# Diagonal state-space convolution followed by a quantized gated feed-forward layer

A Trainium2 kernel in raw Bass, and a series of changes to it. Each change is traced through the code, then its result is given.

The kernel builds convolution kernels and state tables in a setup phase, then runs over 32 groups of four channels as a software pipeline. Iteration `i` convolves group `i`, prepares the states of group `i + 1`, runs the gate and up products of group `i - 1` and the down product of group `i - 2`. The PE does matmuls and transposes, the scalar engine makes high parts and `Silu`, the pool engine makes low parts, the vector engine masks, scales and quantizes, and the sync queue loads and stores. SBUF and PSUM buffers are fixed and several names share the same bytes. Only explicit semaphores order the engines, with awaited counts that grow by a fixed stride per group.

## The inputs

The reference program's inputs, by name, type and shape:

~~~text
x: float32 [32, 128, 2048]
itok_B_78_3631: int32 [32]
L0_cond_log_dt: float32 [128]
L0_cond_C: float32 [128, 64, 2]
L0_cond_log_A_real: float32 [128, 64]
L0_cond_A_imag: float32 [128, 64]
L0_cond_D: float32 [128]
L0_ffn_w_gate: float32 [1024, 2048]
L0_ffn_s_wgate: float32 [1024]
L0_ffn_w_up: float32 [1024, 2048]
L0_ffn_s_wup: float32 [1024]
L0_ffn_w_down: float32 [2048, 1024]
L0_ffn_s_wdown: float32 [2048]
L0_ffn_inv_gate: float32 [2048]
L0_ffn_inv_up: float32 [2048]
L0_ffn_inv_inter: float32 [1024]
~~~

## The kernel

This version passes the check below. Parts that the changes do not touch are left out, as marked.

~~~python
import math
import concourse.bass as bass
from concourse import mybir
from contextlib import ExitStack
F32 = mybir.dt.float32
BF16 = mybir.dt.bfloat16
F16 = mybir.dt.float16
I32 = mybir.dt.int32
U8 = mybir.dt.uint8
ALU = mybir.AluOpType
ACT = mybir.ActivationFunctionType
AX = mybir.AxisListType
B, H, L = 32, 128, 2048
INNER = 1024
P = 128
NB = L // P
CPG = P // B
GROUPS = H // CPG
COLS = NB * B
MODES = 64
SUPER = 2 * P
STATES = L // SUPER - 1
SCOLS = STATES * B
STEPS = 3
SPLITS = ((0, 6), (1, 5), (2, 4), (4, 7))
KIN = INNER // P
QMAX = 127.0
ROUND = 1.5 * 2.0 ** 23
KSCALE = 128.0
LIMIT = 10.0
IN_STEPS = 9
PAD = P
KROW = PAD + SUPER
NPOW = 11
LOG_C, NC_E = 5, 32
NC_F = SUPER // NC_E
ROUND_H = 512 // NC_E
K_ROUNDS = H // ROUND_H
GROW_H = 90
FIRST_H = 2 * CPG
W_P1, W_P2, W_LAM, W_E1, W_E2, W_ALL = 0, 5, 10, 16, 24, 32
TWO_PI = 2.0 * math.pi
C1 = 6.28125
C2 = 0.0019350051879882812
C3 = TWO_PI - C1 - C2
LN2_HI = 0.693359375
LN2_LO = math.log(2.0) - LN2_HI
def program(nc, x_tok, x_conv, lens, log_dt, c_ri, log_ar, a_im, d_row, w_gate, s_gate, w_up, s_up,
            w_down, s_down, inv_gate, inv_up, inv_inter, out):
    ctx = ExitStack()
    with ctx:
        def sb(name, shape, dt):
            return ctx.enter_context(nc.sbuf_tensor(name, shape, dt))
        def ps(name, shape, dt):
            return ctx.enter_context(nc.psum_tensor(name, shape, dt))
        def sem(name):
            return ctx.enter_context(nc.semaphore(name))
        kpad = nc.dram_tensor("kpad", (H, 2, KROW), F16, kind="Internal")
        z_dram = nc.dram_tensor("z_dram", (P, H * NC_E), F32, kind="Internal")
        e_dram = nc.dram_tensor("e_dram", (P, H * 2 * NC_F), F32, kind="Internal")
        lam_dram = nc.dram_tensor("lam_dram", (P, GROUPS, 2 * 2 * STEPS * CPG), F16, kind="Internal")
# ... lines 62 to 103 left out
        hup = xs[:, 0, INNER:L]
        hb = xs[:, 0, INNER:INNER + INNER // 2].bitcast(BF16)
        qi = xs[:, 0, INNER + INNER // 2:L].bitcast(BF16)
        xsi = hgate
        qiT = tab_t[:, 0:2, :, :].rearrange("p a b c -> p (a b c)").bitcast(BF16).rearrange("p (k t) -> p k t", t=P)
        halfpi = sb("halfpi", [P, 1], F32)
        room = wd[:, :, :].rearrange("p a b -> p (a b)").bitcast(F32)
        z_all = room.rearrange("p (f h c) -> p f h c", f=2, h=H)
        grow_t = xs[:, :, :].rearrange("p f (h c) -> p f h c", h=H)
        grow_s = inv_gu[:, 1, :].rearrange("p (f h c) -> p f h c", f=2, h=H)
        win = xs[:, :, :].rearrange("p f l -> p (f l)").rearrange("p (w k n) -> p w k n", k=2, n=MODES)
        win_f = xo[:, 0:L // 2].rearrange("p (w k n) -> p w k n", k=2, n=MODES)
        z32 = xo[:, L // 2:L].rearrange("p (a r n) -> p a r n", r=2, n=MODES)
        e_all = inv_gu[:, 0, :].rearrange("p (h e a) -> p h e a", e=2, a=NC_F)
        zb = sw_d[:, 0:2 * (NPOW + 1) * MODES].rearrange("p (k r n) -> p k r n", r=2, n=MODES)
        nz = NPOW * MODES
        qf = q[:, :, :].rearrange("p a b -> p (a b)").bitcast(F32)
        qTf = qT[:, :, :, :].rearrange("p a b c -> p (a b c)").bitcast(F32)
        pw_x, pw_t = qf[:, 0:nz], qf[:, nz:2 * nz]
# ... lines 123 to 159 left out
        w_in = sem("w_in")
        wd_in = sem("wd_in")
        id_step = sem("id_step")
        iota_set = sem("iota_set")
        zero_set = sem("zero_set")
        zero_out = sem("zero_out")
        prep = sem("prep")
        dt_ready = sem("dt_ready")
        angle = sem("angle")
        abs_ready = sem("abs_ready")
        sin_done = sem("sin_done")
        zb_ready = sem("zb_ready")
        g_ready = sem("g_ready")
        m_ready = sem("m_ready")
        m_root = sem("m_root")
        r_ready = sem("r_ready")
        cplx = sem("cplx")
        wp_ready = sem("wp_ready")
        wf_raw = sem("wf_raw")
# ... lines 179 to 245 left out
        block = ctx.enter_context(nc.Block())
        def is_int(i):
            return isinstance(i, int)
        def parts(i):
            if not is_int(i):
                return True, True, True, True
            return i < GROUPS, i + 1 < GROUPS, 1 <= i <= GROUPS, i >= 2
        def iterations(engine, one):
            for i in range(3):
                one(i)
            with engine.Fori(3, GROUPS - 1) as i:
                one(i)
            for i in range(GROUPS - 1, GROUPS + 2):
                one(i)
        def grow(engine, then, ready, hs):
            m = hs.stop - hs.start
            for k in range(LOG_C):
                n = 2 ** k
                lo, hi = slice(0, n), slice(n, 2 * n)
                room = grow_s if k < LOG_C - 1 else grow_t
                p1 = zt_p[:, k, hs].unsqueeze(2).to_broadcast([P, m, n])
                p2 = zt_p[:, LOG_C + k, hs].unsqueeze(2).to_broadcast([P, m, n])
                if k == LOG_C - 1:
                    engine.wait_ge(turned, 10)
                for f in range(2):
                    engine.tensor_tensor(out=z_all[:, f, hs, hi], in0=z_all[:, f, hs, lo], in1=p1, op=ALU.mult)
                    last = engine.tensor_tensor(out=room[:, f, hs, lo], in0=z_all[:, 1 - f, hs, lo], in1=p2,
                                                op=ALU.mult)
                then(last)
                engine.tensor_tensor(out=z_all[:, 0, hs, hi], in0=z_all[:, 0, hs, hi], in1=room[:, 0, hs, lo],
                                     op=ALU.add)
                last = engine.tensor_tensor(out=z_all[:, 1, hs, hi], in0=z_all[:, 1, hs, hi], in1=room[:, 1, hs, lo],
                                            op=ALU.subtract)
                if k < LOG_C - 1:
                    then(last)
            last.then_inc(ready, 1)
        def entry(k):
            at = W_LAM + k
            return turn_ps[at // 4][:, P * (at % 4):P * (at % 4) + P].rearrange("p (g c) -> p g c", c=CPG)
        @block.sync
        def _(sp):
# ... lines 287 to 293 left out
            sp.dma_start(kp[:, :, 0:PAD], zero).then_inc(zero_out, 16)
            sp.wait_ge(lam16_ready, 2)
            sp.dma_start(ld, lam16).then_inc(lam_out, 16)
            sp.wait_ge(we_ready, 1)
            sp.wait_ge(wf_ready, 1)
            for row, src in ((inv_i, inv_inter), (sw_g, s_gate), (sw_u, s_up), (sw_d, s_down)):
                sp.dma_start(row[:, :], src.partition_broadcast(P)).then_inc(tab_in, 16)
            sp.wait_ge(moved_e, 4)
            sp.dma_start(ed, e_all.rearrange("p h e a -> p (h e a)")).then_inc(e_out, 16)
            sp.wait_ge(z_ready, 2)
            za = z_all[:, 0, :, :].rearrange("p h c -> p (h c)")
            sp.dma_start(zd[:, 0:FIRST_H * NC_E], za[:, 0:FIRST_H * NC_E]).then_inc(z_out, 16)
            sp.wait_ge(mask_ready, 1)
            def load_x(g, c):
                if not (is_int(g) and g == 0 and c == 0):
                    if c == 0:
                        sp.wait_ge(u_lo, CPG * g - 1)
                    elif c == 2:
                        sp.wait_ge(u_lo, CPG * g + 1)
                    elif not (is_int(g) and g < 2):
                        sp.wait_ge(qT_done, 4 * g - 6)
                    elif g == 1:
                        sp.wait_ge(u_lo, CPG)
                sp.dma_start(x_at[c], x_conv[CPG * g + c, :, :]).then_inc(x_in[c], 16)
            def load_t(g):
                sp.dma_start(tab_t[:, :, :, :].rearrange("p a b c -> p (a b) c"),
                             bass.AP(kpad, 1 + g * (CPG * 2 * KROW), [[1, P], [KROW, 2 * CPG], [1, SUPER]])
                             ).then_inc(tt_in, 16)
            def load_z(g):
                for rows, f, p0 in ((slice(0, P), 0, 0), (slice(0, 64), 1, 64), (slice(64, P), 1, 0)):
                    sp.dma_start(zs[rows, f, :, :].rearrange("p h c -> p (h c)"),
                                 bass.AP(z_dram, g * (CPG * NC_E) + p0 * H * NC_E,
                                         [[H * NC_E, rows.stop - rows.start], [1, CPG * NC_E]])).then_inc(zs_in, 16)
                sp.dma_start(es[:, :, :, :].rearrange("p h e a -> p (h e a)"),
                             bass.AP(e_dram, g * (CPG * 2 * NC_F), [[2 * H * NC_F, P], [1, CPG * 2 * NC_F]])
                             ).then_inc(zs_in, 16)
            def load_lam(g):
                sp.dma_start(lam_s[:, :, :, :, :].rearrange("p a b c d -> p (a b c d)"), ld[:, g, :]).then_inc(ls_in, 16)
            def one(i):
                conv, state, gu, down = parts(i)
                if down:
                    if not (is_int(i) and i == 2):
                        sp.wait_ge(o_out, 16 * (i - 2))
                    sp.dma_start(xo[:, :], x_tok[i - 2, :, :]).then_inc(xo_in, 16)
                if state:
                    load_x(i + 1, 0)
                    load_x(i + 1, 1)
                    load_x(i + 1, 3)
                    load_x(i + 1, 2)
                    if down:
                        sp.wait_ge(dn_done, 4 * (i - 2) + 4)
                    else:
                        sp.wait_ge(conv_done, CPG * i + 4)
                    load_t(i + 1)
                    if not (is_int(i) and i + 2 >= GROUPS):
                        sp.wait_ge(d_step, 2 * (i + 2))
                        load_z(i + 2)
                        sp.wait_ge(lam_ready, 2 * STEPS * (i + 2))
                        load_lam(i + 2)
                if down:
                    sp.wait_ge(o_ready, 4 * (i - 2) + 4)
                    sp.dma_start(out[i - 2, :, :], xo[:, :]).then_inc(o_out, 16)
            for c in (0, 1, 3):
                load_x(0, c)
            sp.wait_ge(lam_out, 16)
            load_lam(0)
            sp.wait_ge(z_out, 16)
            sp.wait_ge(e_out, 16)
            sp.wait_ge(zs_in, 64)
            for row, src in ((inv_gu[:, 0, :], inv_gate), (inv_gu[:, 1, :], inv_up)):
                sp.dma_start(row, src.partition_broadcast(P)).then_inc(tab_in, 16)
            for t in range(0, K_ROUNDS, 2):
                sp.wait_ge(k_hi, t + 2)
                sp.wait_ge(k_lo, t + 2)
                rows = slice(ROUND_H * t, ROUND_H * t + 2 * ROUND_H)
                for g in range(2):
                    sp.dma_start(kp[rows, g, PAD:KROW].rearrange("h (a c) -> a h c", c=NC_E),
                                 k_st[0:NC_F, g, rows, :]).then_inc(k_out[min(t, 1)], 16)
            sp.wait_ge(k_out[0], 32)
            sp.wait_ge(zero_out, 16)
            load_t(0)
            load_x(0, 2)
            sp.dma_start(zd[:, FIRST_H * NC_E:H * NC_E], za[:, FIRST_H * NC_E:H * NC_E]).then_inc(z_rest, 16)
            sp.wait_ge(d_step, 2)
            load_z(1)
            sp.wait_ge(lam_ready, 2 * STEPS)
            load_lam(1)
            sp.wait_ge(z_rest, 16)
            sp.wait_ge(k_out[1], 32 * (K_ROUNDS // 2 - 1))
            for i in range(3):
                one(i)
            with sp.Fori(3, GROUPS - 2) as i:
                one(i)
            for i in range(GROUPS - 2, GROUPS + 2):
                one(i)
            sp.wait_ge(o_out, 16 * GROUPS)
        @block.gpsimd
        def _(pool):
# ... lines 392 to 407 left out
            def turn(ins):
                step[0] += 1
                ins.then_inc(angle, 1)
                pool.wait_ge(angle, step[0])
# ... lines 412 to 423 left out
            for k in range(0, NB, 4):
                for w, src in ((wg, w_gate), (wu, w_up)):
                    pool.dma_start(w[:, k:k + 4, :], src[k:k + 4, :, :].rearrange("k p n -> p k n")).then_inc(w_in, 16)
            parts_done = [0]
            def turn_c(ins):
                parts_done[0] += 1
                ins.then_inc(cplx, 1)
                pool.wait_ge(cplx, parts_done[0])
            def product(dst_r, dst_i, a_r, a_i, b_r, b_i, m):
                t0, t1, t2, t3 = (t[:, 0:m, :] for t in t_pool)
                pool.tensor_tensor(out=t0, in0=a_r, in1=b_r, op=ALU.mult)
                pool.tensor_tensor(out=t1, in0=a_i, in1=b_i, op=ALU.mult)
                pool.tensor_tensor(out=t2, in0=a_r, in1=b_i, op=ALU.mult)
                turn_c(pool.tensor_tensor(out=t3, in0=a_i, in1=b_r, op=ALU.mult))
                pool.tensor_tensor(out=dst_r, in0=t0, in1=t1, op=ALU.subtract)
                turn_c(pool.tensor_tensor(out=dst_i, in0=t2, in1=t3, op=ALU.add))
# ... lines 440 to 459 left out
            def make_d(g, first):
                pool.wait_ge(zs_in, 64 * g + 64)
                if not first:
                    pool.wait_ge(s_done, CPG * g)
                for f, dst in ((0, d32), (1, d32b)):
                    if f and not first:
                        pool.wait_ge(step_done, STEPS * g)
                    pool.tensor_tensor(out=dst, in0=zs[:, f, :, :].unsqueeze(2).to_broadcast([P, CPG, NC_F, NC_E]),
                                       in1=es[:, :, f, :].unsqueeze(3).to_broadcast([P, CPG, NC_F, NC_E]),
# ... lines 469 to 471 left out
            def low_part(g, c):
                pool.wait_ge(u_hi, CPG * g + c + 1)
                pool.tensor_tensor(out=u[:, c, 1, :], in0=x_at[c], in1=u[:, c, 0, :], op=ALU.subtract).then_inc(u_lo, 1)
            def rotation(g, j, v):
                if j == 0 and v == 0:
                    pool.wait_ge(ls_in, 16 * g + 16)
                    pool.wait_ge(d_ready, g + 1)
                pool.tensor_tensor(
                    out=lam[:, v, j, :, :, :].rearrange("p c f n -> p (c f) n"),
                    in0=i64[:, :].unsqueeze(1).to_broadcast([P, 2 * CPG, MODES]),
                    in1=lam_s[:, v, j, :, :].rearrange("p c f -> p (c f)").unsqueeze(2).to_broadcast(
                        [P, 2 * CPG, MODES]), op=ALU.mult).then_inc(lam_ready, 1)
            def low_c(g):
                pool.wait_ge(c_hi, g + 1)
                pool.tensor_tensor(out=tab_c[:, :, 1, :], in0=d32.rearrange("p h a c -> p h (a c)"),
                                   in1=tab_c[:, :, 0, :], op=ALU.subtract).then_inc(c_lo, 1)
# ... lines 488 to 506 left out
            pool.wait_ge(z_rest, 16)
            pool.wait_ge(k_done, K_ROUNDS)
            for k in range(0, KIN, 2):
                pool.dma_start(wd[:, k:k + 2, :], w_down[k:k + 2, :, :].rearrange("k p n -> p k n")).then_inc(wd_in, 16)
            with pool.Fori(1, GROUPS) as g:
                group(g)
        @block.scalar
        def _(act):
            act.wait_ge(id_step, 10)
            act.wait_ge(angle, 14)
            act.activation(pw_m, pw_a, ACT.Abs).then_inc(abs_ready, 1)
            act.activation(pw_w, pw_a, ACT.Sin).then_inc(sin_done, 1)
            act.wait_ge(abs_ready, 1)
            act.activation(pw_m, pw_m, ACT.Sin, scale=-1.0, bias=halfpi[:, 0:1]).then_inc(sin_done, 1)
            for t in range(3):
                act.wait_ge(turned, t + 1)
                n = min(4, W_LAM - 4 * t)
                act.activation(zt_p[:, 4 * t:4 * t + n, :], turn_ps[t][:, 0:P * n].rearrange("p (w h) -> p w h", h=H),
                               ACT.Copy).then_inc(moved_p, 1)
            for n in range(2):
                act.wait_ge(m_ready, n + 1)
                act.activation(sm[11 + n], sm[10], ACT.Sqrt).then_inc(m_root, 1)
                if n == 0:
                    act.wait_ge(turned, 4)
                    for k in range(2 * STEPS):
                        last = act.activation(lam_parts[:, 0, k // 2, k % 2, :, :], entry(k), ACT.Copy)
                    last.then_inc(lam16_ready, 1)
            act.wait_ge(wf_raw, 1)
            act.activation(win_f[:, :, 1, :], win_f[:, :, 1, :], ACT.Copy, scale=-1.0).then_inc(wf_ready, 1)
            act.wait_ge(we_raw, 1)
            act.activation(win[:, W_E1:W_E2, 1, :], win[:, W_E1:W_E2, 0, :], ACT.Copy).then_inc(we_ready, 1)
            act.activation(win[:, W_E2:W_ALL, 0, :], win[:, W_E2:W_ALL, 1, :], ACT.Copy, scale=-1.0).then_inc(we_ready, 1)
            for t in (8, 9):
                act.wait_ge(turned, t - 3)
                act.activation(zt_f[:, 4 * (t - 8):4 * (t - 8) + 4, :], turn_ps[t].rearrange("p (w h) -> p w h", h=H),
                               ACT.Copy).then_inc(moved_f, 1)
            for t in range(4, 8):
                act.wait_ge(turned, t + 3)
                e, a = (t - 4) // 2, 4 * (t % 2)
                act.activation(e_all[:, :, e, a:a + 4].rearrange("p h a -> p a h"),
                               turn_ps[t].rearrange("p (a h) -> p a h", h=H), ACT.Copy).then_inc(moved_e, 1)
            def high_c(g):
                act.wait_ge(d_ready, g + 1)
                if is_int(g) and g == 0:
                    act.wait_ge(zero_out, 16)
                else:
                    act.wait_ge(conv_done, CPG * g)
                act.activation(tab_c[:, :, 0, :], d32.rearrange("p h a c -> p h (a c)"), ACT.Copy).then_inc(c_hi, 1)
            def turned_b(g):
                for n in range(2):
                    act.wait_ge(bT_done, 2 * g + n + 1)
                    act.activation(tab_b[:, 2 * n:2 * n + 2, :, :].rearrange("p a b c -> p (a b c)"),
                                   s_16[:, 1024 * n:1024 * n + 1024], ACT.Copy).then_inc(tb_ready, 1)
            def high_part(g, c, first=False):
                act.wait_ge(x_in[c], 16 * (g + 1) if c % 2 else 32 * g + 16 + 8 * c)
                if not first:
                    act.wait_ge(conv_done, CPG * g - CPG + c + 1)
                act.activation(u[:, c, 0, :], x_at[c], ACT.Copy).then_inc(u_hi, 1)
            def high_states(g, n):
                a, b = SPLITS[n]
                if n == 0:
                    act.wait_ge(s_done, CPG * g + CPG)
                    if not is_int(g) or g > 0:
                        act.wait_ge(conv_done, CPG * g)
                else:
                    act.wait_ge(step_done, STEPS * g + n)
                act.activation(xst[:, 0, :, B * a:B * b], s_ps[:, :, B * a:B * b], ACT.Copy,
                               scale=sign[:, 0:1]).then_inc(x_hi, 1)
            def one(i):
                conv, state, gu, down = parts(i)
                if state:
                    high_part(i + 1, 0)
                    high_part(i + 1, 1)
                if down:
                    act.wait_ge(ti_ready, i - 1)
                    act.activation(qi, xsi, ACT.Copy, bias=-ROUND).then_inc(qi_ready, 1)
                    act.wait_ge(qiT_done, i - 1)
                    act.activation(qiT[:, :, :].rearrange("p k t -> p (k t)"), mm_bf[:, 1, :],
                                   ACT.Copy).then_inc(qiT_sb, 1)
                if state:
                    high_part(i + 1, 2)
                    high_part(i + 1, 3)
                    high_c(i + 1)
                    turned_b(i + 1)
                if state:
                    high_states(i + 1, 0)
                    high_states(i + 1, 1)
                if conv:
                    if state:
                        act.wait_ge(u_lo, CPG * i + 8)
                    act.wait_ge(t_ready, 2 * i + 1)
                    act.activation(q[:, 0, :], xs[:, 0, :], ACT.Copy, bias=-ROUND).then_inc(q_ready, 1)
                if state:
                    high_states(i + 1, 2)
                if gu:
                    act.wait_ge(g_scaled, 2 * i - 1)
                    act.activation(hgate[:, 0:512], hgate[:, 0:512], ACT.Silu).then_inc(silu_done, 1)
                if conv:
                    act.wait_ge(t_ready, 2 * i + 2)
                    act.wait_ge(yT_done, 2 * i + 2)
                    act.activation(q[:, 1, :], xs[:, 1, :], ACT.Copy, bias=-ROUND).then_inc(q_ready, 1)
                if state:
                    high_states(i + 1, 3)
                if gu:
                    act.wait_ge(g_scaled, 2 * i)
                    act.activation(hgate[:, 512:1024], hgate[:, 512:1024], ACT.Silu).then_inc(silu_done, 1)
                if conv:
                    for n in range(4):
                        act.wait_ge(qT_done, 4 * i + n + 1)
                        bank = tp_ps[:, n, :] if n < 2 else s_bf[:, n - 2, :]
                        act.activation(qT[:, n // 2, 8 * (n % 2):8 * (n % 2) + 8, :].rearrange("p k t -> p (k t)"),
                                       bank, ACT.Copy).then_inc(qT_sb, 1)
# ... lines 619 to 635 left out
        def _(dve):
            steps = [0]
            def then(ins):
                steps[0] += 1
                ins.then_inc(prep, 1)
                dve.wait_ge(prep, steps[0])
# ... lines 642 to 671 left out
            then(dve.tensor_tensor(out=zb[:, 0:NPOW, 1, :], in0=mk, in1=sk, op=ALU.mult))
            dve.memset(amax[:, :], 0.0).then_inc(zb_ready, 1)
            zr, zi = zb[:, 0:LOG_C, 0, :], zb[:, 0:LOG_C, 1, :]
            for r in range(2):
# ... lines 676 to 680 left out
            dve.tensor_copy(wl[:, :, 1, 0, :], zb[:, 8:8 + STEPS, 1, :])
            dve.tensor_scalar(wl[:, :, 1, 1, :], zb[:, 8:8 + STEPS, 0, :], -1.0, None, ALU.mult).then_inc(wp_ready, 1)
            zr0, zi0 = zb[:, 0, 0, :], zb[:, 0, 1, :]
            c0, c1 = cin[:, :, 0], cin[:, :, 1]
# ... lines 685 to 687 left out
            def product(dst_r, dst_i, a_r, a_i, b_r, b_i, w0, w1, w2, w3):
                dve.tensor_tensor(out=w0, in0=a_r, in1=b_r, op=ALU.mult)
                dve.tensor_tensor(out=w1, in0=a_i, in1=b_i, op=ALU.mult)
                dve.tensor_tensor(out=w2, in0=a_r, in1=b_i, op=ALU.mult)
                then(dve.tensor_tensor(out=w3, in0=a_i, in1=b_r, op=ALU.mult))
                dve.tensor_tensor(out=dst_r, in0=w0, in1=w1, op=ALU.subtract)
                then(dve.tensor_tensor(out=dst_i, in0=w2, in1=w3, op=ALU.add))
# ... lines 695 to 706 left out
            then(dve.scalar_tensor_tensor(out=gi, in0=t0, scalar=2.0 * KSCALE, in1=den, op0=ALU.mult, op1=ALU.mult))
            dve.memset(amax[:, :], 0.0).then_inc(g_ready, 1)
            gzr, gzi = sm[8], sm[9]
            product(gzr, gzi, gr, gi, zr0, zi0, *sm[0:4])
# ... lines 711 to 714 left out
            def newton(x):
                then(dve.tensor_scalar(x, x, 1e-18, None, ALU.max))
                then(dve.reciprocal(t1, x))
                then(dve.tensor_tensor(out=t1, in0=t1, in1=arg, op=ALU.mult))
                then(dve.tensor_tensor(out=x, in0=x, in1=t1, op=ALU.add))
                then(dve.tensor_scalar(x, x, 0.5, None, ALU.mult))
# ... lines 721 to 734 left out
            then(dve.tensor_tensor(out=rd, in0=rd, in1=pos, op=ALU.mult))
            dve.tensor_tensor(out=root[:, 0, :], in0=rb, in1=rd, op=ALU.add)
            then(dve.tensor_tensor(out=root[:, 1, :], in0=ra, in1=rd, op=ALU.subtract))
            dve.memset(amax[:, :], 0.0).then_inc(r_ready, 1)
            dve.wait_ge(iota_set, 1)
            dve.wait_ge(len_in, 16)
            dve.tensor_tensor(out=mask[:, :].rearrange("p (i b) -> p i b", b=B),
                              in0=iota_t.rearrange("p (i b) -> p i b", b=B),
                              in1=len_t.unsqueeze(1).to_broadcast([P, NB, B]), op=ALU.is_lt).then_inc(mask_ready, 1)
            dve.wait_ge(lam16_ready, 1)
            for k in range(2 * STEPS):
                j, f = k // 2, k % 2
                last = dve.tensor_tensor(out=lam_parts[:, 1, j, f, :, :], in0=entry(k), in1=lam_parts[:, 0, j, f, :, :],
                                         op=ALU.subtract)
            last.then_inc(lam16_ready, 1)
            dve.wait_ge(moved_p, 3)
            dve.memset(z_all[0:64, 0, :, 0], 1.0)
            dve.memset(z_all[64:P, 0, :, 0], 0.0)
            dve.memset(z_all[0:64, 1, :, 0], 0.0)
            then(dve.memset(z_all[64:P, 1, :, 0], 1.0))
            dve.memset(amax[:, :], 0.0).then_inc(z_one, 1)
            grow(dve, then, z_ready, slice(0, GROW_H))
            dve.wait_ge(moved_e, 4)
            dve.wait_ge(z_ready, 2)
            dve.tensor_copy(zs[:, :, :, :], z_all[:, :, 0:CPG, :])
            dve.tensor_copy(es[:, :, :, :], e_all[:, 0:CPG, :, :]).then_inc(zs_in, 64)
            def low_k(t):
                hs = slice(ROUND_H * t, ROUND_H * t + ROUND_H)
                dve.wait_ge(k_hi, t + 1)
                dve.tensor_tensor(out=k_st[0:NC_F, 1, hs, :].rearrange("p h c -> p (h c)"),
                                  in0=k_ps[t % len(k_ps)][0:NC_F, :],
                                  in1=k_st[0:NC_F, 0, hs, :].rearrange("p h c -> p (h c)"),
                                  op=ALU.subtract).then_inc(k_lo, 1)
            dve.wait_ge(drow_in, 16)
            then(dve.tensor_scalar(drow, drow, KSCALE, None, ALU.mult))
# ... lines 770 to 777 left out
            def low_states(g, n):
                a, b = SPLITS[n]
                dve.wait_ge(x_hi, 4 * g + n + 1)
                dve.scalar_tensor_tensor(out=xst[:, 1, :, B * a:B * b], in0=s_ps[:, :, B * a:B * b],
                                         scalar=sign[:, 0:1], in1=xst[:, 0, :, B * a:B * b], op0=ALU.mult,
                                         op1=ALU.subtract).then_inc(x_lo, 1)
            def y_rows(i, c):
                dve.wait_ge(conv_done, CPG * i + c + 1)
                if c == 0 and not (is_int(i) and i == 0):
                    dve.wait_ge(qT_done, 4 * i)
                dve.scalar_tensor_tensor(out=y[:, :, c, :], in0=y_ps[:, c % 2, :].rearrange("p (i b) -> p i b", b=B),
                                         scalar=1.0 / KSCALE, in1=mask[:, :].rearrange("p (i b) -> p i b", b=B),
                                         op0=ALU.mult, op1=ALU.mult).then_inc(y_ready, 1)
            def scaled(i, g):
                dve.wait_ge(yT_done, 2 * i + 2)
                dve.tensor_tensor(out=xs[:, g, :], in0=tp_ps[:, :, :].rearrange("p a b -> p (a b)"),
                                  in1=inv_gu[:, g, :], op=ALU.mult).then_inc(xs_ready, 1)
            def largest(i, g):
                dve.wait_ge(xs_ready, 2 * i + g + 1)
                dve.tensor_reduce(amax[:, g:g + 1], xs[:, g, :], axis=AX.X, op=ALU.max,
                                  apply_absolute_value=True).then_inc(amax_ready, 1)
            def rounded(i, g):
                n = 2 * i + g + 1
                dve.wait_ge(amax_ready, n)
                dve.tensor_scalar(sc[:, g:g + 1], amax[:, g:g + 1], 1.0 / QMAX, 1e-8, ALU.mult,
                                  ALU.max).then_inc(sc_ready, 1)
                dve.wait_ge(sc_ready, n)
                dve.reciprocal(rs[:, g:g + 1], sc[:, g:g + 1]).then_inc(rs_ready, 1)
                dve.wait_ge(rs_ready, n)
                dve.tensor_scalar(xs[:, g, :], xs[:, g, :], rs[:, g:g + 1], ROUND, ALU.mult,
                                  ALU.add).then_inc(t_ready, 1)
            def result(o, n):
                part = slice(512 * n, 512 * n + 512)
                if n == 0:
                    dve.wait_ge(xo_in, 16 * o + 16)
                dve.wait_ge(dn_done, 4 * o + n + 1)
                dve.scalar_tensor_tensor(out=mm_ps[:, n % 2, :], in0=mm_ps[:, n % 2, :], scalar=sc_i[:, 0:1],
                                         in1=sw_d[:, part], op0=ALU.mult, op1=ALU.mult).then_inc(o_scaled, 1)
                dve.wait_ge(o_scaled, 4 * o + n + 1)
                dve.tensor_tensor(out=xo[:, part], in0=mm_ps[:, n % 2, :], in1=xo[:, part],
                                  op=ALU.add).then_inc(o_ready, 1)
            def gate(m, n):
                part = slice(512 * n, 512 * n + 512)
                dve.wait_ge(gu_done, 4 * m + 2 * n + 1)
                dve.scalar_tensor_tensor(out=hgate[:, part], in0=mm_ps[:, 0, :], scalar=sc_old[:, 0:1],
                                         in1=sw_g[:, part], op0=ALU.mult, op1=ALU.mult).then_inc(g_scaled, 1)
            def up(m, n):
                part = slice(512 * n, 512 * n + 512)
                dve.wait_ge(gu_done, 4 * m + 2 * n + 2)
                dve.scalar_tensor_tensor(out=hup[:, part], in0=mm_ps[:, 1, :], scalar=sc_old[:, 1:2],
                                         in1=sw_u[:, part], op0=ALU.mult, op1=ALU.mult).then_inc(u_scaled, 1)
            def inner(m, n):
                at = IN_STEPS * m + 3 * n
                part = slice(512 * n, 512 * n + 512)
                dve.wait_ge(silu_done, 2 * m + n + 1)
                dve.wait_ge(u_scaled, 2 * m + n + 1)
                dve.tensor_tensor(out=hgate[:, part], in0=hgate[:, part], in1=hup[:, part],
                                  op=ALU.mult).then_inc(in_step, 1)
                dve.wait_ge(in_step, at + 1)
                dve.tensor_scalar(hb[:, part], hgate[:, part], LIMIT, -LIMIT, ALU.min, ALU.max).then_inc(in_step, 1)
                dve.wait_ge(in_step, at + 2)
                dve.tensor_tensor(out=xsi[:, part], in0=hb[:, part], in1=inv_i[:, part],
                                  op=ALU.mult).then_inc(in_step, 1)
            def one(i):
                conv, state, gu, down = parts(i)
                if conv:
                    y_rows(i, 0)
                if down:
                    dve.wait_ge(in_step, IN_STEPS * (i - 2) + 6)
                    dve.tensor_reduce(amax_i[:, :], xsi, axis=AX.X, op=ALU.max,
                                      apply_absolute_value=True).then_inc(in_step, 1)
                if conv:
                    y_rows(i, 1)
                if down:
                    m = i - 2
                    dve.wait_ge(in_step, IN_STEPS * m + 7)
                    dve.tensor_scalar(sc_i[:, :], amax_i[:, :], 1.0 / QMAX, 1e-8, ALU.mult, ALU.max).then_inc(in_step, 1)
                    dve.wait_ge(in_step, IN_STEPS * m + 8)
                    dve.reciprocal(rs_i[:, :], sc_i[:, :]).then_inc(in_step, 1)
                    dve.wait_ge(in_step, IN_STEPS * m + 9)
                    dve.tensor_scalar(xsi, xsi, rs_i[:, 0:1], ROUND, ALU.mult, ALU.add).then_inc(ti_ready, 1)
                if conv:
                    y_rows(i, 2)
                    y_rows(i, 3)
                if gu:
                    dve.wait_ge(sc_ready, 2 * i)
                    dve.tensor_copy(sc_old[:, :], sc[:, :]).then_inc(so_ready, 1)
                if conv:
                    if down:
# ... lines 867 to 891 left out
                    rounded(i, 1)
                if state:
                    low_states(i + 1, 2)
                if gu:
                    up(i - 1, 0)
                    gate(i - 1, 1)
                if state:
                    low_states(i + 1, 3)
                if gu:
                    inner(i - 1, 0)
                    up(i - 1, 1)
                    inner(i - 1, 1)
            for n in range(4):
                low_states(0, n)
            dve.wait_ge(tab_in, 16 * 6)
            dve.wait_ge(k_out[0], 32)
            dve.wait_ge(k_out[1], 32 * (K_ROUNDS // 2 - 1))
            for i in range(2):
                one(i)
            one(2)
            with dve.Fori(3, GROUPS - 1) as i:
# ... lines 913 to 916 left out
        def _(pe):
            def turn(t, src):
                for k in range(4):
                    last = pe.transpose(turn_ps[t][:, P * k:P * k + P], src[:, k, :, :].rearrange("p k n -> p (k n)"),
                                        identf)
                last.then_inc(turned, 1)
            pe.wait_ge(id_step, 10)
            pe.wait_ge(wp_ready, 1)
            for t in range(4):
                turn(t, win[:, 4 * t:4 * t + 4, :, :])
            pe.wait_ge(wf_ready, 1)
            pe.wait_ge(moved_p, 3)
            pe.wait_ge(lam16_ready, 2)
            for t in (8, 9):
                turn(t, win_f[:, 4 * (t - 8):4 * (t - 8) + 4, :, :])
# ... lines 932 to 934 left out
            pe.wait_ge(moved_f, 2)
            pe.wait_ge(moved_e, 4)
            pe.wait_ge(z_ready, 2)
            for t in range(K_ROUNDS):
                if t >= len(k_ps):
                    pe.wait_ge(k_lo, t - len(k_ps) + 1)
                for k in range(ROUND_H):
                    h = ROUND_H * t + k
                    last = pe.matmul(k_ps[t % len(k_ps)][0:NC_F, NC_E * k:NC_E * k + NC_E], zt_f[:, :, h],
                                     z_all[:, 0, h, :], start=True, stop=True)
                last.then_inc(k_done, 1)
            pe.wait_ge(k_lo, K_ROUNDS)
            PARTS = ((0, 0), (0, 1), (1, 0))
            def blocks(ap, first, count):
                return ap.rearrange("p (k f b) -> p k f b", f=2, b=B)[:, first // 2:first // 2 + count, first % 2, :]
            def turn_b(g):
                pe.wait_ge(c_lo, g + 1)
                if not (is_int(g) and g < 2):
                    pe.wait_ge(qT_sb, 4 * g - 4)
                if not (is_int(g) and g == 0):
                    pe.wait_ge(x_lo, 4 * g)
                for c in range(CPG):
                    for w in range(2):
                        for odd in range(2):
                            at = SUPER * (2 * c + w) + P * odd
                            last = pe.transpose(s_16[:, at:at + P], tab_c[:, c, w, P * (1 - odd):P * (1 - odd) + P],
                                                ident16[:, :])
                    if c % 2:
                        last.then_inc(bT_done, 1)
            def states(g, c):
                pe.wait_ge(tb_ready, 2 * g + c // 2 + 1)
                pe.wait_ge(u_hi, CPG * g + c + 1)
                pe.wait_ge(u_lo, CPG * g + c + 1)
                for odd in range(2):
                    for w, v in PARTS:
                        last = pe.matmul(s_ps[:, c, 0:SCOLS].rearrange("p (k b) -> p k b", b=B),
                                         tab_b[:, c, w, P * odd:P * odd + P], blocks(u[:, c, v, :], odd, STATES),
                                         start=(c % 2 == 0 and odd == 0 and w == 0 and v == 0),
                                         stop=(odd == 1 and w == 1), skip_group_check=True)
                last.then_inc(s_done, 1)
            def double(g, n):
                pe.wait_ge(lam_ready, 2 * (STEPS * g + n + 1))
                pe.wait_ge(x_lo, 4 * g + n + 1)
                d = 2 ** n
                for c in range(CPG):
                    for w, v in PARTS:
                        last = pe.matmul(s_ps[:, c, B * d:SCOLS], lam[:, w, n, c, :, :].rearrange("p f n -> p (f n)"),
                                         xst[:, v, c, 0:SCOLS - B * d], start=False, stop=(w == 1),
                                         skip_group_check=True)
                last.then_inc(step_done, 1)
# ... lines 985 to 1005 left out
            def one(i):
# ... lines 1007 to 1015 left out
                if conv:
# ... lines 1017 to 1019 left out
                    for half in range(2):
                        for k in range(8):
                            blk = 8 * half + k
                            last = pe.transpose(tp_ps[:, half, P * k:P * k + P],
                                                y[:, blk, :, :].rearrange("p c b -> p (c b)"), ident[:, :])
                        last.then_inc(yT_done, 1)
                if down:
                    pe.wait_ge(qiT_sb, i - 1)
                if is_int(i) and i == 2:
                    pe.wait_ge(wd_in, 16 * (KIN // 2))
                for n in range(4):
                    if down:
                        if n >= 2:
                            pe.wait_ge(o_ready, 4 * (i - 2) + n - 1)
                        for k in range(KIN):
                            last = pe.matmul(mm_ps[:, n % 2, :], qiT[:, k, :], wd[:, k, 512 * n:512 * n + 512],
# ... lines 1036 to 1046 left out
                for n in range(4):
                    if gu:
                        if n < 2 and down:
                            pe.wait_ge(o_ready, 4 * (i - 2) + n + 3)
                        if n == 2:
                            pe.wait_ge(g_scaled, 2 * i - 1)
                        if n == 3:
                            pe.wait_ge(u_scaled, 2 * i - 1)
                        w = (wg, wu)[n % 2]
                        for k in range(NB):
# ... lines 1057 to 1062 left out
                if conv:
                    for n in range(4):
                        if n == 0:
                            pe.wait_ge(q_ready, 2 * i + 2)
                            pe.wait_ge(xs_ready, 2 * i + 2)
                        if n == 2 and state:
                            pe.wait_ge(x_lo, 4 * i + 8)
                        for k in range(8):
                            blk = 8 * (n % 2) + k
                            bank = tp_ps[:, n, P * k:P * k + P] if n < 2 else s_bf[:, n - 2, P * k:P * k + P]
                            last = pe.transpose(bank, q[:, n // 2, P * blk:P * blk + P], ident[:, :])
                        last.then_inc(qT_done, 1)
            turn_b(0)
            for c in range(CPG):
                states(0, c)
            for n in range(STEPS):
                double(0, n)
            pe.wait_ge(mask_ready, 1)
            iterations(pe, one)
def kernel(x, itok_B_78_3631, L0_cond_log_dt, L0_cond_C, L0_cond_log_A_real, L0_cond_A_imag, L0_cond_D,
           L0_ffn_w_gate, L0_ffn_s_wgate, L0_ffn_w_up, L0_ffn_s_wup, L0_ffn_w_down, L0_ffn_s_wdown,
           L0_ffn_inv_gate, L0_ffn_inv_up, L0_ffn_inv_inter):
    import numpy as np
# ... lines 1086 to 1100 left out
    args = {k: nc.dram_tensor(k, a.shape, mybir.dt.from_np(a.dtype), kind="ExternalInput").ap()
            for k, a in data.items()}
    out = nc.dram_tensor("out", (GROUPS, P, L), F32, kind="ExternalOutput").ap()
# ... lines 1104 to 1108 left out
~~~

## The check

Each version is built for the chip and then run in the instruction-level simulator with its race detector on. The run must end, and the outputs must be finite and agree with the reference within bounds. A version can fail by a data race (a PSUM bank conflict among them), a semaphore race, a deadlock, NaN or inf, wrong values, a read of memory that it has not written, or a refusal by the build. The simulator fills memory that was never written with NaN and refuses most reads of bytes that still belong to an earlier tile.

## Change 1, to the kernel above

~~~diff
--- before.py
+++ after.py
@@ -28,7 +28,6 @@
 ROUND = 1.5 * 2.0 ** 23
 KSCALE = 128.0
 LIMIT = 10.0
-IN_STEPS = 9
 PAD = P
 KROW = PAD + SUPER
 NPOW = 11
@@ -755,7 +754,6 @@
             dve.memset(amax[:, :], 0.0).then_inc(z_one, 1)
             grow(dve, then, z_ready, slice(0, GROW_H))
             dve.wait_ge(moved_e, 4)
-            dve.wait_ge(z_ready, 2)
             dve.tensor_copy(zs[:, :, :, :], z_all[:, :, 0:CPG, :])
             dve.tensor_copy(es[:, :, :, :], e_all[:, 0:CPG, :, :]).then_inc(zs_in, 64)
             def low_k(t):
@@ -826,35 +824,31 @@
                 dve.wait_ge(gu_done, 4 * m + 2 * n + 2)
                 dve.scalar_tensor_tensor(out=hup[:, part], in0=mm_ps[:, 1, :], scalar=sc_old[:, 1:2],
                                          in1=sw_u[:, part], op0=ALU.mult, op1=ALU.mult).then_inc(u_scaled, 1)
-            def inner(m, n):
-                at = IN_STEPS * m + 3 * n
-                part = slice(512 * n, 512 * n + 512)
-                dve.wait_ge(silu_done, 2 * m + n + 1)
-                dve.wait_ge(u_scaled, 2 * m + n + 1)
-                dve.tensor_tensor(out=hgate[:, part], in0=hgate[:, part], in1=hup[:, part],
-                                  op=ALU.mult).then_inc(in_step, 1)
-                dve.wait_ge(in_step, at + 1)
-                dve.tensor_scalar(hb[:, part], hgate[:, part], LIMIT, -LIMIT, ALU.min, ALU.max).then_inc(in_step, 1)
-                dve.wait_ge(in_step, at + 2)
-                dve.tensor_tensor(out=xsi[:, part], in0=hb[:, part], in1=inv_i[:, part],
-                                  op=ALU.mult).then_inc(in_step, 1)
+            def inner_a(m):
+                dve.wait_ge(silu_done, 2 * m + 2)
+                dve.wait_ge(u_scaled, 2 * m + 2)
+                dve.tensor_tensor(out=hgate, in0=hgate, in1=hup, op=ALU.mult).then_inc(in_step, 1)
+                dve.wait_ge(in_step, 6 * m + 1)
+                dve.tensor_scalar(hb, hgate, LIMIT, -LIMIT, ALU.min, ALU.max).then_inc(in_step, 1)
+                dve.wait_ge(in_step, 6 * m + 2)
+                dve.tensor_tensor(out=xsi, in0=hb, in1=inv_i[:, :], op=ALU.mult).then_inc(in_step, 1)
             def one(i):
                 conv, state, gu, down = parts(i)
                 if conv:
                     y_rows(i, 0)
                 if down:
-                    dve.wait_ge(in_step, IN_STEPS * (i - 2) + 6)
+                    dve.wait_ge(in_step, 6 * (i - 2) + 3)
                     dve.tensor_reduce(amax_i[:, :], xsi, axis=AX.X, op=ALU.max,
                                       apply_absolute_value=True).then_inc(in_step, 1)
                 if conv:
                     y_rows(i, 1)
                 if down:
                     m = i - 2
-                    dve.wait_ge(in_step, IN_STEPS * m + 7)
+                    dve.wait_ge(in_step, 6 * m + 4)
                     dve.tensor_scalar(sc_i[:, :], amax_i[:, :], 1.0 / QMAX, 1e-8, ALU.mult, ALU.max).then_inc(in_step, 1)
-                    dve.wait_ge(in_step, IN_STEPS * m + 8)
+                    dve.wait_ge(in_step, 6 * m + 5)
                     dve.reciprocal(rs_i[:, :], sc_i[:, :]).then_inc(in_step, 1)
-                    dve.wait_ge(in_step, IN_STEPS * m + 9)
+                    dve.wait_ge(in_step, 6 * m + 6)
                     dve.tensor_scalar(xsi, xsi, rs_i[:, 0:1], ROUND, ALU.mult, ALU.add).then_inc(ti_ready, 1)
                 if conv:
                     y_rows(i, 2)
@@ -898,9 +892,8 @@
                 if state:
                     low_states(i + 1, 3)
                 if gu:
-                    inner(i - 1, 0)
                     up(i - 1, 1)
-                    inner(i - 1, 1)
+                    inner_a(i - 1)
             for n in range(4):
                 low_states(0, n)
             dve.wait_ge(tab_in, 16 * 6)
~~~

The change replaces the two half-width `inner` calls with one full-width `inner_a`, renumbers `in_step` to six per group, and removes `dve.wait_ge(z_ready, 2)` before the copies into `zs` and `es`. Two things are to be checked: whether `grow`'s last writes to `z_all[:, :, 0:CPG, :]` have finished before the copy into `zs` reads them, and whether every `in_step` wait matches six increments per group.

In `grow`, every round ends with an add into `z_all[:, 0, hs, hi]` and a subtract into `z_all[:, 1, hs, hi]`. For `k` from 0 to 3, `then(last)` waits for the subtract. At `k` equal to 4 that branch is skipped, and only `last.then_inc(ready, 1)` marks the subtract, on `z_ready`. The copy into `zs` reads `z_all[:, :, 0:CPG, :]`, whose columns 16 to 31 that last add and subtract wrote.

The wait left in front of the copy is `moved_e` at 4. The scalar engine raises it once `turned` has reached 7 to 10, and the last round of `grow` itself starts only at `turned` 10, so `moved_e` can be complete while that round runs. The Trainium skill's page "VectorE: DVE Perf Modes" says that program order does not make a same-engine read after write safe. The copy reads the add's output with no wait on it.

For `in_step`, `inner_a` adds three and the reduce, `sc_i` and `rs_i` one each. That makes six, and the waits match. The unordered copy in the setup decides.

Verdict: it fails with a data race.

Result: the version failed with a data race.

~~~text
RaceCondition: Single-core race (core 0)
READ(wd) without proper synchronization with prior op WRITE(wd) which is DVE instruction #141, but this READ is only synchronized with DVE instructions through #140.
Prior Instruction I-1130 : DVE TensorTensor wait:S[prep]>=81 out=[dt.float32@wd_set+16:[[8192, 128], [32, 90], [1, 16]]] in=[dt.float32@wd_set+16:[[8192, 128], [32, 90], [1, 16]], dt.float32@xs_set:[[4096, 128], [1, 1440]]] op=AluOpType.add 
Current Instruction I-1133 : DVE TensorCopy wait:S[moved_e]>=4 out=[dt.float32@zs_set:[[256, 128], [1, 256]]] in=[dt.float32@wd_set:[[8192, 128], [4096, 2], [1, 128]]] 
~~~

## Change 2, to the kernel above

~~~diff
--- before.py
+++ after.py
@@ -28,7 +28,6 @@
 ROUND = 1.5 * 2.0 ** 23
 KSCALE = 128.0
 LIMIT = 10.0
-IN_STEPS = 9
 PAD = P
 KROW = PAD + SUPER
 NPOW = 11
@@ -826,35 +825,31 @@
                 dve.wait_ge(gu_done, 4 * m + 2 * n + 2)
                 dve.scalar_tensor_tensor(out=hup[:, part], in0=mm_ps[:, 1, :], scalar=sc_old[:, 1:2],
                                          in1=sw_u[:, part], op0=ALU.mult, op1=ALU.mult).then_inc(u_scaled, 1)
-            def inner(m, n):
-                at = IN_STEPS * m + 3 * n
-                part = slice(512 * n, 512 * n + 512)
-                dve.wait_ge(silu_done, 2 * m + n + 1)
-                dve.wait_ge(u_scaled, 2 * m + n + 1)
-                dve.tensor_tensor(out=hgate[:, part], in0=hgate[:, part], in1=hup[:, part],
-                                  op=ALU.mult).then_inc(in_step, 1)
-                dve.wait_ge(in_step, at + 1)
-                dve.tensor_scalar(hb[:, part], hgate[:, part], LIMIT, -LIMIT, ALU.min, ALU.max).then_inc(in_step, 1)
-                dve.wait_ge(in_step, at + 2)
-                dve.tensor_tensor(out=xsi[:, part], in0=hb[:, part], in1=inv_i[:, part],
-                                  op=ALU.mult).then_inc(in_step, 1)
+            def inner_a(m):
+                dve.wait_ge(silu_done, 2 * m + 2)
+                dve.wait_ge(u_scaled, 2 * m + 2)
+                dve.tensor_tensor(out=hgate, in0=hgate, in1=hup, op=ALU.mult).then_inc(in_step, 1)
+                dve.wait_ge(in_step, 6 * m + 1)
+                dve.tensor_scalar(hb, hgate, LIMIT, -LIMIT, ALU.min, ALU.max).then_inc(in_step, 1)
+                dve.wait_ge(in_step, 6 * m + 2)
+                dve.tensor_tensor(out=xsi, in0=hb, in1=inv_i[:, :], op=ALU.mult).then_inc(in_step, 1)
             def one(i):
                 conv, state, gu, down = parts(i)
                 if conv:
                     y_rows(i, 0)
                 if down:
-                    dve.wait_ge(in_step, IN_STEPS * (i - 2) + 6)
+                    dve.wait_ge(in_step, 6 * (i - 2) + 3)
                     dve.tensor_reduce(amax_i[:, :], xsi, axis=AX.X, op=ALU.max,
                                       apply_absolute_value=True).then_inc(in_step, 1)
                 if conv:
                     y_rows(i, 1)
                 if down:
                     m = i - 2
-                    dve.wait_ge(in_step, IN_STEPS * m + 7)
+                    dve.wait_ge(in_step, 6 * m + 4)
                     dve.tensor_scalar(sc_i[:, :], amax_i[:, :], 1.0 / QMAX, 1e-8, ALU.mult, ALU.max).then_inc(in_step, 1)
-                    dve.wait_ge(in_step, IN_STEPS * m + 8)
+                    dve.wait_ge(in_step, 6 * m + 5)
                     dve.reciprocal(rs_i[:, :], sc_i[:, :]).then_inc(in_step, 1)
-                    dve.wait_ge(in_step, IN_STEPS * m + 9)
+                    dve.wait_ge(in_step, 6 * m + 6)
                     dve.tensor_scalar(xsi, xsi, rs_i[:, 0:1], ROUND, ALU.mult, ALU.add).then_inc(ti_ready, 1)
                 if conv:
                     y_rows(i, 2)
@@ -898,9 +893,8 @@
                 if state:
                     low_states(i + 1, 3)
                 if gu:
-                    inner(i - 1, 0)
                     up(i - 1, 1)
-                    inner(i - 1, 1)
+                    inner_a(i - 1)
             for n in range(4):
                 low_states(0, n)
             dve.wait_ge(tab_in, 16 * 6)
~~~

The change replaces the two half-width `inner` calls with one full-width `inner_a` after `up(i - 1, 1)`, and renumbers the `in_step` waits to six per group. Two things are to be checked: whether every `in_step` wait names the count reached when the write it guards has finished, and whether `hb`, which shares bytes with `hup`, is written only after `hup` has been read in full.

`inner_a(m)` raises `in_step` to `6 * m + 1`, `+ 2` and `+ 3`, with a wait on the preceding count before its second and third instruction. In `one(m + 2)` the reduce waits for `6 * (i - 2) + 3` and makes it `6 * m + 4`; `sc_i` waits for that and makes 5, the reciprocal waits for 5 and makes 6, and the rounding waits for 6. Only afterwards does the same `one` call `inner_a(m + 1)`, whose first increment is `6 * (m + 1) + 1`. Each count is therefore reached by exactly the write that its waiter reads.

`hup` is columns 1024 to 2047 of `xs[:, 0, :]`, and `hb` is 1024 bf16 values over columns 1024 to 1535. The first multiply reads all of `hup` after `u_scaled` and `silu_done` reach `2 * m + 2`, so both halves are there. The clip writes `hb` only after `6 * m + 1`, when that read has ended. The third instruction overwrites `xsi`, which is `hgate`, after `6 * m + 2`, when the clip has read it.

Verdict: it passes the check.

Result: the version passed the check.

## Change 3, to the kernel above

~~~diff
--- before.py
+++ after.py
@@ -350,7 +350,12 @@
                         load_z(i + 2)
                         sp.wait_ge(lam_ready, 2 * STEPS * (i + 2))
                         load_lam(i + 2)
-                if down:
+                if is_int(i) and i == GROUPS + 1:
+                    for n in range(4):
+                        sp.wait_ge(o_ready, 4 * (i - 2) + n + 1)
+                        part = slice(512 * n, 512 * n + 512)
+                        sp.dma_start(out[i - 2, :, part], xo[:, part]).then_inc(o_out, 16)
+                elif down:
                     sp.wait_ge(o_ready, 4 * (i - 2) + 4)
                     sp.dma_start(out[i - 2, :, :], xo[:, :]).then_inc(o_out, 16)
             for c in (0, 1, 3):
@@ -369,6 +374,7 @@
                 for g in range(2):
                     sp.dma_start(kp[rows, g, PAD:KROW].rearrange("h (a c) -> a h c", c=NC_E),
                                  k_st[0:NC_F, g, rows, :]).then_inc(k_out[min(t, 1)], 16)
+            load_x(0, 2)
             sp.wait_ge(k_out[0], 32)
             sp.wait_ge(zero_out, 16)
             load_t(0)
~~~

The change stores the last group's `xo` in four column slices, each adding 16 to `o_out`, and adds a `load_x(0, 2)` before the wait on `k_out[0]`, keeping the later one. Two things are to be checked: whether the `x_in` counts that `high_part` awaits still mean that `x_at[c]` is loaded and stable, and whether the final wait on `o_out` covers all four slices.

For even `c`, `high_part` awaits `32 * g + 16 + 8 * c`: 16 and 32 for channels 0 and 2 of group 0, then 48 for channel 0 of group 1. So one count serves both channels and expects two loads of 16 per group. With the added call, `load_x(0, 2)` runs twice. Both calls wait only for `u_lo` at 1, and between them stand waits on `k_out[0]` and `zero_out`, which count other transfers.

Both transfers write `x_at[2]`. The Trainium skill's page "DMA: Bandwidth & Descriptors" says that transfers on one queue are not ordered in their writes; a wait on the first one's full count orders them. No such wait exists, so the second write races with the first. The bytes are equal, but the duplicate also lifts the count to 48, so `high_part(1, 0)` can read before its own load lands.

At the end, 31 groups give `o_out` 496 and four slices add 64. The wait for `16 * GROUPS`, 512, leaves 48 increments uncovered. This second fault lies at the program's end, the duplicate load in its setup.

Verdict: it fails with a data race.

Result: the version failed with a data race.

~~~text
RaceCondition: Single-core race (core 0)
WRITE(xc) without proper synchronization with prior op WRITE(xc) that updates xc_in to 32, but this WRITE only waited on xc_in >= 16. Both are SDMA packets (numbered per (queue, engine) ring, over the whole run, in the order their producers registered them): prior is packets on HWDGE queue of SP (qSPDynamicHW) engines 0,1,2,3,4,5,6,7,8,9,10,11,12,13,14,15 (#28 on engine 0); current is packets on HWDGE queue of SP (qSPDynamicHW) engines 0,1,2,3,4,5,6,7,8,9,10,11,12,13,14,15 (#30 on engine 0): same ring (engine 0), but no packet from #28 up to (not including) #30 carries DMB or WB, and a bit on  [cut]
[cut]
~~~

## Change 4, to the kernel above

~~~diff
--- before.py
+++ after.py
@@ -843,7 +843,7 @@
                 if conv:
                     y_rows(i, 0)
                 if down:
-                    dve.wait_ge(in_step, IN_STEPS * (i - 2) + 6)
+                    dve.wait_ge(in_step, 6 * (i - 2) + 3)
                     dve.tensor_reduce(amax_i[:, :], xsi, axis=AX.X, op=ALU.max,
                                       apply_absolute_value=True).then_inc(in_step, 1)
                 if conv:
~~~

The change lowers the `in_step` value awaited before the `tensor_reduce` over `xsi` from `IN_STEPS * (i - 2) + 6` to `6 * (i - 2) + 3`, leaving `inner` as it was. Two things are to be checked: whether the awaited value implies that `inner(m, 1)` has finished writing `xsi` in every group, and whether the reduce's own increment is the one that `IN_STEPS * m + 7` awaits.

`inner` still runs twice per group and adds three each time. For group 0, `inner(0, 0)` makes `in_step` 1 to 3 and `inner(0, 1)` makes it 4 to 6; the sixth increment belongs to the multiply that writes `xsi[:, 512:1024]`. At `i` equal to 2 the new wait is for `6 * 0 + 3`, which is 3. That is met when the first half of `xsi` is written. The `tensor_reduce` reads all 1024 columns, so its read of the second half is ordered by no wait. For later groups `6 * m + 3` is at most `9 * m`, a count reached before `inner(m, 0)` begins.

The reduce's own increment is the seventh of its group, and `IN_STEPS * m + 7` asks for exactly that, so the second place holds.

`y_rows(2, 0)` stands between the multiply and the reduce. The Trainium skill's page "VectorE: DVE Perf Modes" found a stale read gone with one intervening vector instruction, so in group 0 what is broken is the race detector's rule: the read of `xsi` lacks its semaphore. In the last two groups `conv` is false and no vector instruction stands between.

Verdict: it fails with a data race.

Result: the version failed with a data race.

~~~text
RaceCondition: Single-core race (core 0)
READ(xs) without proper synchronization with prior op WRITE(xs) which is DVE instruction #212, but this READ is only synchronized with DVE instructions through #211.
Prior Instruction I-1280 : DVE TensorTensor wait:S[in_step]>=5 out=[dt.float32@xs_set+512:[[4096, 128], [1, 512]]] in=[dt.bfloat16@xs_set+2560:[[8192, 128], [1, 512]], dt.float32@inv_i_set+512:[[1024, 128], [1, 512]]] op=AluOpType.mult  update:S[in_step]++1
Current Instruction I-1285 : DVE TensorReduce wait:S[in_step]>=3 out=[dt.float32@amax_i_set:[[1, 128], [1, 1]]] in=[dt.float32@xs_set:[[4096, 128], [1, 1024]]] op=AluOpType.max axis=AxisListType.X apply_absolute_value=True  update:S[in_step]++1
~~~

## Change 5, on top of change 2

~~~diff
--- before.py
+++ after.py
@@ -517,19 +517,9 @@
             act.activation(pw_w, pw_a, ACT.Sin).then_inc(sin_done, 1)
             act.wait_ge(abs_ready, 1)
             act.activation(pw_m, pw_m, ACT.Sin, scale=-1.0, bias=halfpi[:, 0:1]).then_inc(sin_done, 1)
-            for t in range(3):
-                act.wait_ge(turned, t + 1)
-                n = min(4, W_LAM - 4 * t)
-                act.activation(zt_p[:, 4 * t:4 * t + n, :], turn_ps[t][:, 0:P * n].rearrange("p (w h) -> p w h", h=H),
-                               ACT.Copy).then_inc(moved_p, 1)
             for n in range(2):
                 act.wait_ge(m_ready, n + 1)
                 act.activation(sm[11 + n], sm[10], ACT.Sqrt).then_inc(m_root, 1)
-                if n == 0:
-                    act.wait_ge(turned, 4)
-                    for k in range(2 * STEPS):
-                        last = act.activation(lam_parts[:, 0, k // 2, k % 2, :, :], entry(k), ACT.Copy)
-                    last.then_inc(lam16_ready, 1)
             act.wait_ge(wf_raw, 1)
             act.activation(win_f[:, :, 1, :], win_f[:, :, 1, :], ACT.Copy, scale=-1.0).then_inc(wf_ready, 1)
             act.wait_ge(we_raw, 1)
@@ -740,6 +730,21 @@
             dve.tensor_tensor(out=mask[:, :].rearrange("p (i b) -> p i b", b=B),
                               in0=iota_t.rearrange("p (i b) -> p i b", b=B),
                               in1=len_t.unsqueeze(1).to_broadcast([P, NB, B]), op=ALU.is_lt).then_inc(mask_ready, 1)
+            for t in range(4):
+                dve.wait_ge(turned, t + 1)
+                src = turn_ps[t].rearrange("p (w h) -> p w h", h=H)
+                lo, hi = 4 * t, min(4 * t + 4, W_LAM)
+                if hi > lo:
+                    last = dve.tensor_copy(zt_p[:, lo:hi, :], src[:, 0:hi - lo, :])
+                if t < 2:
+                    last.then_inc(moved_p, 1)
+            lv = lam16.rearrange("p g (v j c f) -> p v j f g c", v=2, j=STEPS, f=2)
+            def entry(k):
+                at = 4 * 2 + 2 + k
+                return turn_ps[at // 4][:, P * (at % 4):P * (at % 4) + P].rearrange("p (g c) -> p g c", c=CPG)
+            for k in range(2 * STEPS):
+                last = dve.tensor_copy(lv[:, 0, k // 2, k % 2, :, :], entry(k))
+            last.then_inc(lam16_ready, 1)
             dve.wait_ge(lam16_ready, 1)
             for k in range(2 * STEPS):
                 j, f = k // 2, k % 2
~~~

The change moves the copies from `turn_ps` into `zt_p` and the first half of `lam16` from the scalar engine to the vector engine, with a local `entry` and view `lv`. Two things are to be checked: whether `moved_p` reaches the 3 that the vector engine and the PE await, and whether `lv` addresses the same elements of `lam16` as `lam_parts`.

In the version it starts from, the scalar engine raised `moved_p` three times; that loop is gone. The new loop on the vector engine copies `zt_p` rows 0 to 3, 4 to 7 and 8 to 9 for `t` of 0, 1 and 2, and nothing at `t` of 3, where `lo` is 12 and `hi` is 10. The line `if t < 2:` lets only two of these copies increment `moved_p`. The count stops at 2.

The vector engine then meets its own `dve.wait_ge(moved_p, 3)` with both increments behind it, so it never enters `grow` and never raises `z_ready`. The PE stops at `pe.wait_ge(moved_p, 3)` after four turns, so `turned` stays 4. The scalar engine asks for `turned` 5 at `t` of 8, and `moved_e`, raised after that, stays 0 under the sync queue's wait for 4.

`lv` splits a group's 48 columns as `(v j c f)`, the order in which `load_lam` fills `lam_s` and `rotation` reads it, and `4 * 2 + 2 + k` equals `W_LAM + k`. That place is sound but does not help.

Verdict: it deadlocks.

Result: the version deadlocked.

~~~text
DeadlockException: Deadlock detected!
simulate(): machine quiescent with 35 timeline(s) still parked — deadlock:
  core 0 I-1086: parked on SemWait { wait: SyncWait { sync_type: semaphore, id: 127, ant_name: Some("moved_p"), wait_mode: sem_ge_imm, wait_value: Some(3), wait_reg: None }, receive_overhead_ns: 7 }
  core 0 I-1087: parked on DeviceAcquire { device: Engine { engine: DVE, component: WAIT_STAGE }, role: OTHER, parts: DeviceParts { mask: 65535, mode: 0 } }
  core 0 I-1088: parked on DeviceAcquire { device: Engine { engine: DVE, component: WAIT_STAGE }, role: OTHER, parts: DeviceParts { mask: 65535, mode: 0 } }
  core 0 I-1089: parked on DeviceAcquire { device: Engine { engine: DVE, component: WAIT_STAGE }, role: OTHER, parts: DeviceParts { mask: 65535, mode: 0 } }
[cut]
~~~

## Change 6, to the kernel above

~~~diff
--- before.py
+++ after.py
@@ -741,23 +741,35 @@
             dve.tensor_tensor(out=mask[:, :].rearrange("p (i b) -> p i b", b=B),
                               in0=iota_t.rearrange("p (i b) -> p i b", b=B),
                               in1=len_t.unsqueeze(1).to_broadcast([P, NB, B]), op=ALU.is_lt).then_inc(mask_ready, 1)
+            for t in range(4):
+                dve.wait_ge(turned, t + 1)
+                src = turn_ps[t].rearrange("p (w h) -> p w h", h=H)
+                lo, hi = 4 * t, min(4 * t + 4, W_LAM)
+                if hi > lo:
+                    last = dve.tensor_copy(zt_p[:, lo:hi, :], src[:, 0:hi - lo, :])
+                if t < 2:
+                    last.then_inc(moved_p, 1)
+            lv = lam16.rearrange("p g (v j c f) -> p v j f g c", v=2, j=STEPS, f=2)
+            def entry(k):
+                at = 4 * 2 + 2 + k
+                return turn_ps[at // 4][:, P * (at % 4):P * (at % 4) + P].rearrange("p (g c) -> p g c", c=CPG)
+            for k in range(2 * STEPS):
+                last = dve.tensor_copy(lv[:, 0, k // 2, k % 2, :, :], entry(k))
+            last.then_inc(lam16_ready, 1)
             dve.wait_ge(lam16_ready, 1)
             for k in range(2 * STEPS):
                 j, f = k // 2, k % 2
-                last = dve.tensor_tensor(out=lam_parts[:, 1, j, f, :, :], in0=entry(k), in1=lam_parts[:, 0, j, f, :, :],
+                last = dve.tensor_tensor(out=lv[:, 1, j, f, :, :], in0=entry(k), in1=lv[:, 0, j, f, :, :],
                                          op=ALU.subtract)
             last.then_inc(lam16_ready, 1)
-            dve.wait_ge(moved_p, 3)
+            dve.wait_ge(lam16_ready, 2)
+            dve.memset(amax[:, :], 0.0).then_inc(moved_p, 2)
             dve.memset(z_all[0:64, 0, :, 0], 1.0)
             dve.memset(z_all[64:P, 0, :, 0], 0.0)
             dve.memset(z_all[0:64, 1, :, 0], 0.0)
             then(dve.memset(z_all[64:P, 1, :, 0], 1.0))
             dve.memset(amax[:, :], 0.0).then_inc(z_one, 1)
             grow(dve, then, z_ready, slice(0, GROW_H))
-            dve.wait_ge(moved_e, 4)
-            dve.wait_ge(z_ready, 2)
-            dve.tensor_copy(zs[:, :, :, :], z_all[:, :, 0:CPG, :])
-            dve.tensor_copy(es[:, :, :, :], e_all[:, 0:CPG, :, :]).then_inc(zs_in, 64)
             def low_k(t):
                 hs = slice(ROUND_H * t, ROUND_H * t + ROUND_H)
                 dve.wait_ge(k_hi, t + 1)
~~~

The change adds vector-engine copies from `turn_ps` into `zt_p` and `lam16`, alters `moved_p` and `lam16_ready` signalling there, and removes the copies that filled `zs` and `es`. Two things are to be checked: whether `zt_p` and `lam16` have one ordered writer and counts that imply finished writes, and whether `zs` and `es` are still filled and `zs_in` still reaches 64 for the first group.

The scalar engine keeps its three copies into `zt_p` and its six into `lam_parts[:, 0, ...]`, with one `lam16_ready` increment after the sixth. The vector engine now writes the same data too and adds its own `lam16_ready` increment after its sixth copy. The next line, `dve.wait_ge(lam16_ready, 1)`, asks for one of two increments, and the scalar engine's alone meets it. The subtract at `k` of 0 then reads `lv[:, 0, 0, 0, :, :]`, which the vector engine's first copy wrote, with no wait that implies this copy's end. `moved_p` likewise gets 3 + 2 + 2 increments, and the scalar engine's three alone meet a wait for 3. Five vector copies stand between the racing pair, and one intervening instruction is measured to suffice on the chip, so this break is of the detector's rule.

For `zs_in`, the removed copies gave the first 64. The sync queue waits for 64 before its `load_z(1)`, and `make_d` waits for 64 in group 0, so the count stays 0 and both stall. This second fault stops a chip too, but that sync wait lies behind `z_ready`, which `grow` raises after the subtract.

Verdict: it fails with a data race.

Result: the version failed with a data race.

~~~text
RaceCondition: Single-core race (core 0)
READ(tab_t) without proper synchronization with prior op WRITE(tab_t) which is DVE instruction #105, but this READ is only synchronized with DVE instructions through #99.
Prior Instruction I-1085 : DVE TensorCopy wait:S[turned]>=4 out=[dt.float16@tab_t_set+512:[[2048, 128], [48, 32], [2, 4]]] in=[dt.float32@y_ps_set+256:[[1024, 128], [1, 128]]] 
Current Instruction I-1092 : DVE TensorTensor wait:S[lam16_ready]>=1 out=[dt.float16@tab_t_set+536:[[2048, 128], [48, 32], [2, 4]]] in=[dt.float32@y_ps_set+256:[[1024, 128], [1, 128]], dt.float16@tab_t_set+512:[[2048, 128], [48, 32], [2, 4]]] op=AluOpType.subtract 
~~~

## Change 7, to the kernel above

~~~diff
--- before.py
+++ after.py
@@ -850,11 +850,11 @@
                     y_rows(i, 1)
                 if down:
                     m = i - 2
-                    dve.wait_ge(in_step, IN_STEPS * m + 7)
+                    dve.wait_ge(in_step, 6 * m + 4)
                     dve.tensor_scalar(sc_i[:, :], amax_i[:, :], 1.0 / QMAX, 1e-8, ALU.mult, ALU.max).then_inc(in_step, 1)
-                    dve.wait_ge(in_step, IN_STEPS * m + 8)
+                    dve.wait_ge(in_step, 6 * m + 5)
                     dve.reciprocal(rs_i[:, :], sc_i[:, :]).then_inc(in_step, 1)
-                    dve.wait_ge(in_step, IN_STEPS * m + 9)
+                    dve.wait_ge(in_step, 6 * m + 6)
                     dve.tensor_scalar(xsi, xsi, rs_i[:, 0:1], ROUND, ALU.mult, ALU.add).then_inc(ti_ready, 1)
                 if conv:
                     y_rows(i, 2)
~~~

The change rewrites the three `in_step` waits around `sc_i`, `rs_i` and the rounding of `xsi` with a stride of six per group, leaving `IN_STEPS` and `inner` as they were. Two things are to be checked: whether `6 * m + 4` implies that the `tensor_reduce` has finished writing `amax_i`, and whether `6 * m + 5` and `6 * m + 6` imply finished writes of `sc_i` and `rs_i`.

`inner` still adds six to `in_step` per group, and the reduce still waits for `IN_STEPS * (i - 2) + 6` and adds the seventh. For group 0 the `tensor_scalar` that makes `sc_i` now waits for 4. The count was already 6 when the reduce started, so this wait passes at once and says nothing about the reduce. For later groups `6 * m + 4` lies still further below `9 * m + 6`. The read of `amax_i` is therefore unordered with the reduce's write of it. `y_rows(2, 1)` stands between the two, which on the chip is measured to remove a stale read; the detector asks for the semaphore.

The reciprocal waits for 5 and the rounding for 6, both reached before the reduce, while `sc_i` and `rs_i` are the eighth and ninth increments. These reads follow their writers with no vector instruction between, and `rs_i[:, 0:1]` is a per-partition scalar, the kind of operand that the chip is measured to read stale. This second fault harms the chip as well, but `amax_i` comes first in the stream.

Verdict: it fails with a data race.

Result: the version failed with a data race.

~~~text
RaceCondition: Single-core race (core 0)
READ(amax_i) without proper synchronization with prior op WRITE(amax_i) which is DVE instruction #214, but this READ is only synchronized with DVE instructions through #212.
Prior Instruction I-1285 : DVE TensorReduce wait:S[in_step]>=6 out=[dt.float32@amax_i_set:[[1, 128], [1, 1]]] in=[dt.float32@xs_set:[[4096, 128], [1, 1024]]] op=AluOpType.max axis=AxisListType.X apply_absolute_value=True  update:S[in_step]++1
[cut]
~~~
